# A change to a kernel

A Trainium2 kernel in Tile. Each change is traced through the code before it is run; then its result is given, and at the end why.

## The inputs

The reference program's inputs, by name, type and shape:

~~~text
x: float32 [4, 56, 56, 96]
L0_conv_norm_w: float32 [96]
L0_conv_norm_b: float32 [96]
L0_conv_in_w: float32 [384, 96]
L0_conv_out_w: float32 [96, 192]
L0_conv_ssm_dtw: float32 [4, 192, 12]
L0_conv_ssm_dtb: float32 [4, 192]
L0_conv_ssm_xw: float32 [4, 44, 192]
L0_conv_ssm_Alog: float32 [4, 192, 16]
L0_conv_ssm_D: float32 [4, 192]
L0_conv_dir_w: float32 [4]
L0_conv_norm2_w: float32 [96]
L0_conv_norm2_b: float32 [96]
L0_conv_ffn_w1: float32 [384, 96]
L0_conv_ffn_b1: float32 [384]
L0_conv_ffn_w2: float32 [96, 384]
L0_conv_ffn_b2: float32 [96]
L1_conv_dw_w: float32 [96, 1, 3, 3]
L1_conv_dw_b: float32 [96]
L1_conv_bn1_g: float32 [96]
L1_conv_bn1_b: float32 [96]
L1_conv_bn1_m: float32 [96]
L1_conv_bn1_v: float32 [96]
L1_conv_pw_w: float32 [96, 96]
L1_conv_pw_b: float32 [96]
L1_conv_bn2_g: float32 [96]
L1_conv_bn2_b: float32 [96]
L1_conv_bn2_m: float32 [96]
L1_conv_bn2_v: float32 [96]
L1_conv_ln_g: float32 [96]
L1_conv_ln_b: float32 [96]
L1_conv_in_proj_w: float32 [384, 96]
L1_conv_conv_w: float32 [192, 1, 3, 3]
L1_conv_conv_b: float32 [192]
L1_conv_x_proj_w: float32 [4, 38, 192]
L1_conv_dt_w: float32 [4, 192, 6]
L1_conv_dt_b: float32 [4, 192]
L1_conv_A_logs: float32 [768, 16]
L1_conv_Ds: float32 [768]
L1_conv_out_norm_g: float32 [192]
L1_conv_out_norm_b: float32 [192]
L1_conv_out_proj_w: float32 [96, 192]
L1_conv_fus_w: float32 [96, 192]
L1_conv_fus_b: float32 [96]
L1_conv_fus_ln_g: float32 [96]
L1_conv_fus_ln_b: float32 [96]
L2_attn_Wqkv: float32 [96, 288]
L2_attn_bqkv: float32 [288]
L2_attn_Wff: float32 [96, 96]
L2_attn_bff: float32 [96]
L2_ffn_W1: float32 [384, 96]
L2_ffn_b1: float32 [384]
L2_ffn_W2: float32 [96, 384]
L2_ffn_b2: float32 [96]
L3_attn_Wqkv: float32 [96, 288]
L3_attn_bqkv: float32 [288]
L3_attn_Wff: float32 [96, 96]
L3_attn_bff: float32 [96]
L3_ffn_W1: float32 [384, 96]
L3_ffn_b1: float32 [384]
L3_ffn_W2: float32 [96, 384]
L3_ffn_b2: float32 [96]
~~~

## The kernel

This version passes the check below. Parts that the changes do not touch are left out, as marked.

~~~python
from contextlib import ExitStack
from itertools import chain, cycle
import numpy as np
import concourse.bass as bass
import concourse.tile as tile
from concourse import mybir
from concourse._compat import with_exitstack
from concourse.masks import make_identity
F32 = mybir.dt.float32
F16 = mybir.dt.float16
BF16 = mybir.dt.bfloat16
F8 = mybir.dt.float8e5
AF = mybir.ActivationFunctionType
ALU = mybir.AluOpType
AX = mybir.AxisListType
NB = 4
HS = 56
L = HS * HS
C = 96
DI = 192
NS = 16
NE = 2
NG = 3
NQ = 4
NT = 112
CW = 448
CR = CW // HS
NCW = L // CW
CS = 448
ROW = CS + 2
WIDE = NG * ROW + 2
INNER = slice(2, CS + 2)
NCS = L // CS
RANK = (12, 6)
NW, LATE_NW = 13, 20
NWIN = 5
OWN = ()
OWN_TAIL = ()
SPARE = (0.9, 2.4)
ACT_LIMIT, PE_LIMIT = 4.0, 7.0
BANKS, LATE_BANKS = 2, 4
DEPTH, LATE_DEPTH = 3, 6
WARM, PER_P = 6.8, 1.6
ORDER = (((0, 0), (0, 1), (1, 0), (1, 1)), ((0, 1), (1, 0), (1, 1), (0, 0)))
WD = NE * 128 + NE * C + NE + NE * NQ * NG
EXP_AND_LN = 6
class Cols:
    def __init__(self, rows):
        self.rows, self.parts, self.at, self.n = rows, [], {}, 0
    def add(self, name, a):
        a = np.asarray(a)
        a = a.reshape(a.shape[0], -1)
        if a.shape[0] < self.rows:
            a = np.concatenate([a, np.zeros((self.rows - a.shape[0], a.shape[1]), a.dtype)], 0)
        self.at[name] = (self.n, a.shape[1])
        self.parts.append(a)
        self.n += a.shape[1]
    def array(self):
        return np.ascontiguousarray(np.concatenate(self.parts, 1))
def _in_blocks(w):
    u, z = w[..., :DI], w[..., DI:]
    return np.concatenate([u[..., :128], z[..., :128], u[..., 128:], z[..., 128:]], -1)
def lay_out(i):
    i = {k: np.asarray(v) for k, v in i.items()}
    c96, c128, w96, w128, q96, q128 = Cols(C), Cols(128), Cols(C), Cols(128), Cols(C), Cols(128)
    p0, p1 = "L0_conv_", "L1_conv_"
    for n in ("norm_w", "norm_b", "norm2_w", "norm2_b", "ffn_b2"):
        c96.add("0" + n, i[p0 + n][:, None])
    for n in (
        "dw_b bn1_g bn1_b bn1_m bn1_v pw_b bn2_g bn2_b bn2_m bn2_v ln_g ln_b fus_b fus_ln_g fus_ln_b"
    ).split():
        c96.add("1" + n, i[p1 + n][:, None])
    by_row = lambda w: w.reshape(-1, 32, 3, 3).transpose(2, 1, 0, 3).reshape(C, -1)
    c96.add("1dw_w", by_row(i[p1 + "dw_w"]))
    c96.add("1conv_w", by_row(i[p1 + "conv_w"]))
    for l in "23":
        c96.add(l + "bq", i[f"L{l}_attn_bqkv"][:C, None])
        c96.add(l + "bff", i[f"L{l}_attn_bff"][:, None])
        c96.add(l + "b2", i[f"L{l}_ffn_b2"][:, None])
        c128.add(l + "b1", i[f"L{l}_ffn_b1"].reshape(3, 128).T)
    scan = (
        (i[p0 + "ssm_xw"], i[p0 + "ssm_dtw"], i[p0 + "ssm_dtb"], i[p0 + "ssm_Alog"], i[p0 + "ssm_D"]),
        (
            i[p1 + "x_proj_w"],
            i[p1 + "dt_w"],
            i[p1 + "dt_b"],
            i[p1 + "A_logs"].reshape(4, DI, NS),
            i[p1 + "Ds"].reshape(4, DI),
        ),
    )
    wd = np.zeros((2, 4, 128, WD), np.float32)
    for l, (xw, dw, db, al, dd) in enumerate(scan):
        r = RANK[l]
        for k in range(4):
            t = xw[k].T
            m = np.zeros((128, NE, 2, 64), np.float32)
            cb = np.stack([t[:, r + NS :], t[:, r : r + NS]], -1).reshape(NE, C, 4, NQ, 2)
            m[:C, :, 0, :32] = cb.swapaxes(2, 3).reshape(NE, C, 32).swapaxes(0, 1)
            m[:C, :, 0, 32 : 32 + r] = t[:, :r].reshape(NE, C, r).swapaxes(0, 1)
            m[:, :, 1, :32] = m[:, :, 1, 32:] = m[:, :, 0, :32]
            wt = np.zeros((128, DI), np.float32)
            wt[32 : 32 + r] = dw[k].T
            bias = np.zeros((128, NE), np.float32)
            bias[:C] = db[k].reshape(NE, C).T
            a = al[k].reshape(NE, NG, 32, 4, NQ).transpose(2, 3, 0, 4, 1).reshape(128, -1)
            wd[l, k] = np.concatenate([m.reshape(128, -1), wt, bias, a], 1)
        c128.add(f"{l}D", dd.T.reshape(NE, C, 4).swapaxes(0, 1))
    c128.add("0dir", np.broadcast_to(i[p0 + "dir_w"], (128, 4)))
    c128.add("0b1", i[p0 + "ffn_b1"].reshape(3, 128).T)
    for n, v in (
        ("1conv_b", i[p1 + "conv_b"][:, None]),
        ("1g", i[p1 + "out_norm_g"][:, None]),
        ("1b", i[p1 + "out_norm_b"][:, None]),
    ):
        c128.add(n + "a", v[:128])
        c128.add(n + "b", v[128:])
    w96.add("0in", _in_blocks(i[p0 + "in_w"].T))
    w96.add("1in", _in_blocks(i[p1 + "in_proj_w"].T))
    w96.add("0w1", i[p0 + "ffn_w1"].T)
    w96.add("1pw", i[p1 + "pw_w"])
    f = i[p1 + "fus_w"].T
    w96.add("1fa", f[:C])
    w96.add("1fb", f[C:])
    w96.add("1out", i[p1 + "out_proj_w"])
    w = i[p0 + "out_w"].T
    w128.add("0outa", w[:128])
    w128.add("0outb", w[128:])
    w128.add("0w2", i[p0 + "ffn_w2"].T.reshape(3, 128, C).transpose(1, 0, 2))
    for l in "23":
        w96.add(l + "qkv", i[f"L{l}_attn_Wqkv"])
        w96.add(l + "ff", i[f"L{l}_attn_Wff"])
        q96.add(l + "w1", i[f"L{l}_ffn_W1"].T)
        q128.add(l + "w2", i[f"L{l}_ffn_W2"].T.reshape(3, 128, C).transpose(1, 0, 2))
    bqkv = np.stack([i[f"L{l}_attn_bqkv"] for l in "23"])
    cols = {"c96": c96, "c128": c128, "w96": w96, "w128": w128, "q96": q96, "q128": q128}
    arrays = {"x": np.ascontiguousarray(i["x"]).reshape(NB, L, C), "bqkv": bqkv, "wd": wd}
    arrays.update({k: v.array() for k, v in cols.items()})
    return arrays, {k: v.at for k, v in cols.items()}
class Net:
    def __init__(self, ctx, tc, aps, at, out):
        self.tc, self.nc, self.aps, self.at, self.out = tc, tc.nc, aps, at, out
        pool = lambda name, **kw: ctx.enter_context(tc.tile_pool(name=name, **kw))
        self.const = pool("const", bufs=1)
        self.big = pool("big", bufs=1)
        self.psum = pool("psum", bufs=1, space=bass.MemoryType.PSUM)
        self.dram = pool("dram", bufs=1, space=bass.MemoryType.DRAM)
        self.nw, self.nwin, self.depth, self.banks, self.ring = NW, NWIN, DEPTH, BANKS, None
        self.setup()
        self.dg = None
        self.kept = (0, 0, 0)
        self.ready = set()
        self.live, self.g = [], {}
        self.backlog, self.paced = [0.0, 0.0], False
        self.work, self.tables = 0.0, False
        self.both = self.big.tile([C, NE, L], F32, name="U")
        self.U = [self.both[:, e] for e in range(NE)]
        self.Y = [self.big.tile([C, L], F32, name=f"Y{e}") for e in range(NE)]
        self.wp = pool("work", bufs=2)
        self.scan_pool = ExitStack()
        self.sp = self.scan_pool.enter_context(tc.tile_pool(name="scan", bufs=2))
        self.pool = pool
        d = lambda name, *shape: [self.dram.tile(list(shape), F32, name=f"{name}{i}") for i in range(NB)]
        self.ud, self.zd, self.yd, self.xrd = d("u", DI, L), d("z", DI, L), d("y", DI, L), d("xr", C, L)
        self.xw, self.mw = d("x", C, L + 2 * HS), d("m", DI, L + 2 * HS)
        self.xd, self.md = [[t[:, HS : HS + L] for t in a] for a in (self.xw, self.mw)]
    def late(self):
        self.scan_pool.close()
        self.wp = self.pool("late", bufs=2)
        self.nw, self.nwin, self.depth, self.banks = LATE_NW, LATE_DEPTH + 1, LATE_DEPTH, LATE_BANKS
        tags = (("ps", BANKS), ("da0", 1), ("da1", 1), ("da2", 1), ("pp", 1), ("b", 1), ("y", 1))
        self.ring = cycle([t for t in tags for _ in range(t[1])])
    def ps(self):
        tag, bufs = next(self.ring) if self.ring else ("ps", BANKS)
        return self.psum.tile([128, 512], F32, tag=tag, name=tag, bufs=bufs)
    def w(self, rows=128):
        return self.wp.tile([128, CW], F32, tag="w", name="w", bufs=self.nw)[:rows]
    def par(self, group, name):
        a, n = self.at[group][name]
        return self.tiles[group][:, a : a + n]
    def fold(self, name, w, g=None):
        nc = self.nc
        n = w.shape[1]
        o = self.const.tile([C, n], F32, name=name)
        if g is not None:
            nc.vector.tensor_scalar_mul(o, w, g)
            w = o
        ps = self.ps()
        nc.tensor.matmul(ps[:C, :n], self.avg96, w, start=True, stop=True)
        nc.vector.tensor_tensor(o, w, ps[:C, :n], ALU.subtract)
        return o
    def fold_bias(self, name, w, b, extra=None):
        nc = self.nc
        o = self.const.tile([128, 3], F32, name=name)
        ps = self.ps()
        for m in range(3):
            nc.tensor.matmul(ps[:, m : m + 1], w[:, 128 * m : 128 * m + 128], b, start=True, stop=True)
        if extra is None:
            nc.vector.tensor_copy(o, ps[:, :3])
        else:
            nc.vector.tensor_tensor(o, ps[:, :3], extra, ALU.add)
        return o
    def small(self, name, rows, cols, *terms):
        nc = self.nc
        o = self.const.tile([rows, cols], F32, name=name)
        ps = self.ps()
        for i, (a, b) in enumerate(terms):
            nc.tensor.matmul(ps[:rows, :cols], a, b, start=i == 0, stop=i == len(terms) - 1)
        nc.vector.tensor_copy(o, ps[:rows, :cols])
        return o
    def setup(self):
        nc, tc, const = self.nc, self.tc, self.const
        par = self.par
        self.tiles = {}
        for g in ("c96", "c128", "w128"):
            t = const.tile(list(self.aps[g].shape), F32, name=g)
            nc.scalar.dma_start(t, self.aps[g])
            self.tiles[g] = t
        self.qkv = const.tile([C + 1, 2, 3 * C], F32, name="qkv")
        for n in range(2):
            nc.scalar.dma_start(self.qkv[C : C + 1, n, :], self.aps["bqkv"][n : n + 1, :])
        self.ident = const.tile([128, 128], F32, name="ident")
        make_identity(nc, self.ident)
        self.four = const.tile([128, 32], F32, name="four")
        nc.vector.tensor_reduce(self.four, self.ident.rearrange("p (d s) -> p d s", s=4), AX.X, ALU.add)
        self.three = const.tile([C, 32], F32, name="three")
        nc.vector.tensor_reduce(self.three, self.ident[:C, :C].rearrange("p (y d) -> p d y", y=3), AX.X, ALU.add)
        self.avg96 = const.tile([C, C], F32, name="avg96")
        nc.vector.memset(self.avg96, 1.0 / C)
        self.cen96 = const.tile([C, C], F32, name="cen96")
        nc.vector.tensor_tensor(self.cen96, self.ident[:C, :C], self.avg96, ALU.subtract)
        self.avg192 = const.tile([128, 1], F32, name="avg192")
        nc.vector.memset(self.avg192, 1.0 / DI)
        self.neg192 = const.tile([128, 128], F32, name="neg192")
        nc.vector.memset(self.neg192, -1.0 / DI)
        self.cen192 = const.tile([128, 128], F32, name="cen192")
        nc.vector.tensor_tensor(self.cen192, self.ident, self.neg192, ALU.add)
        self.power = const.tile([128, 4], F32, name="power")
        nc.vector.memset(self.power, -0.5)
        self.eps = {}
        for e in (1e-5, 1e-6):
            self.eps[e] = const.tile([128, 1], F32, name=f"eps{int(1e6 * e + 0.5)}")
            nc.vector.memset(self.eps[e], e)
        self.mask = const.tile([C, 6, 16], F32, name="mask")
# ... lines 244 to 252 left out
        w = const.tile([128, 4], F32, name="wts")
        m = const.tile([128, 1], F32, name="wmax")
# ... lines 255 to 261 left out
        self.cscale = const.tile([128, 4], F32, name="cscale")
# ... lines 263 to 267 left out
        for l in range(2):
            dv = par("c128", f"{l}D")[:C].rearrange("p (e k) -> p e k", e=NE)
            s = const.tile([C, NE], F32, name=f"dsum{l}")
            if l == 0:
                dw = const.tile([C, NE, 4], F32, name="dw")
# ... lines 273 to 275 left out
            g = const.tile([C, NE, C], F32, name=f"skip{l}")
# ... lines 277 to 280 left out
        for n, bias in (("bn1", "1dw_b"), ("bn2", "1pw_b")):
            s = const.tile([C, 1], F32, name=n + "s")
            t = const.tile([C, 1], F32, name=n + "t")
            nc.scalar.activation(s, par("c96", f"1{n}_v"), AF.Sqrt, bias=self.eps[1e-5][:C])
            nc.vector.reciprocal(s, s)
            nc.vector.tensor_tensor(s, s, par("c96", f"1{n}_g"), ALU.mult)
            nc.vector.tensor_tensor(t, par("c96", bias), par("c96", f"1{n}_m"), ALU.subtract)
            nc.vector.tensor_tensor(t, t, s, ALU.mult)
            nc.vector.tensor_tensor(t, t, par("c96", f"1{n}_b"), ALU.add)
            bn[n] = (s, t)
        self.bn1 = bn["bn1"]
        self.w1q = const.tile([C, 2, 3, 128], F8, name="w1q")
        self.w2q = const.tile([128, 2, 3, C], F8, name="w2q")
        self.b1q = const.tile([128, 2, 3], F32, name="b1q")
        self.b2q = const.tile([C, 2], F32, name="b2q")
        with tc.tile_pool(name="stage", bufs=1) as st:
            self.sel = const.tile([128, NQ, 128], BF16, name="sel")
            parts = st.tile([128, 128], F32, name="parts")
# ... lines 299 to 306 left out
            self.minus = const.tile([128, 64], BF16, name="minus")
            nc.vector.tensor_scalar(self.minus[64:], self.ident[64:, 64:], -1.0, None, ALU.mult)
            self.zeros = const.tile([128, 2 * HS], BF16, name="zeros")
            nc.vector.memset(self.zeros, 0.0)
            t = st.tile([C, 2, 3, 128], F32, name="q96")
            nc.scalar.dma_start(t.rearrange("p l m f -> p (l m f)"), self.aps["q96"])
            nc.vector.tensor_copy(self.w1q, t, saturate=False)
            t = st.tile([128, 2, 3, C], F32, name="q128")
            nc.scalar.dma_start(t.rearrange("p l m f -> p (l m f)"), self.aps["q128"])
            nc.vector.tensor_copy(self.w2q, t, saturate=False)
            for n, l in enumerate("23"):
                t = st.tile([128, 3], F8, name="b1s")
                nc.vector.tensor_copy(t, par("c128", l + "b1"), saturate=False)
                nc.vector.tensor_copy(self.b1q[:, n, :], t)
                t = st.tile([C, 1], F8, name="b2s")
                nc.vector.tensor_copy(t, par("c96", l + "b2"), saturate=False)
                nc.vector.tensor_copy(self.b2q[:, n : n + 1], t)
            t = st.tile(list(self.aps["w96"].shape), F32, name="w96")
# ... lines 325 to 337 left out
            self.wff = const.tile([C, 2, C], F32, name="wff")
            self.wqt = const.tile([C, 2, C], F32, name="wqt")
            for n, l in enumerate("23"):
                f = st.tile([C, 3 * C], F32, name="qkvf")
# ... lines 342 to 350 left out
            t = st.tile([C, C], F32, name="pws")
# ... lines 352 to 357 left out
            for n, s in (("a", slice(0, 128)), ("b", slice(128, DI))):
                rows = s.stop - s.start
                y = self.small("wy" + n, rows, C, (out[:, s], par("w96", "1fb")))
                for l, p in ((self.wyg, "1g"), (self.wyb, "1b")):
                    t = const.tile([rows, C], F32, name="w" + p + n)
                    nc.vector.tensor_scalar_mul(t, y, par("c128", p + n)[:rows])
                    l.append(t)
    def in_order(self, a, orient, lo, n):
        a = a.rearrange("p (h w) -> p w h" if orient else "p (h w) -> p h w", w=HS)
        return a[:, lo // HS : (lo + n) // HS, :]
    def pp(self):
        return self.psum.tile([128, 512], F32, tag="pp", name="pp", bufs=1)[:, :CS]
    def project_step(self, ch, e):
        if e == 0:
            ch.ps = self.pp()
        self.nc.tensor.matmul(
            ch.ps.rearrange("p (a b) -> p a b", b=HS), ch.par.wx[:, e],
            self.in_order(self.U[e], ch.orient, ch.c * CS, CS), start=e == 0, stop=e == NE - 1,
        )
    def parameters(self, ch):
        nc, sp = self.nc, self.sp
        if ch.step == 0:
            self.p = p = Step()
            wd = sp.tile([128, WD], F32, name="wd")
# ... lines 382 to 388 left out
            p.na = sp.tile([128, NE, NQ, NG], F32, name="na")
            p.carry = sp.tile([128, NE, NQ, NG], F32, name="carry")
        ch.par = self.p
    def inputs(self, ch):
        if ch.first:
            assert (ch.l, ch.i) in self.ready
            for n in range(NCS)[:: -1 if ch.rev else 1]:
                a = slice(n * CS, (n + 1) * CS)
                for e in range(NE):
                    self.nc.sync.dma_start(self.U[e][:, a], self.ud[ch.i][C * e : C * e + C, a])
    def rows(self, ch):
        nc, sp, p = self.nc, self.sp, ch.par
        if ch.step == 0:
            na = p.na.rearrange("p e q g -> p (e q g)")
            nc.scalar.activation(na, p.alog, AF.Exp)
            nc.scalar.mul(na, na, -1.0)
        ch.cf = sp.tile([128, CS], F32, name="cf", bufs=3)
        if ch.l == 0:
            nc.scalar.activation(ch.cf, ch.ps, AF.Copy, scale=self.cscale[:, ch.k : ch.k + 1])
        else:
            nc.scalar.copy(ch.cf, ch.ps)
    def step_size(self, ch, e):
        rows = slice(32, 32 + RANK[ch.l])
        ch.pd = self.pp()[:C]
        self.nc.tensor.matmul(ch.pd, ch.par.wt[rows, C * e : C * e + C], ch.cf[rows], start=True, stop=True)
    def softplus(self, ch, e):
        scalar = self.nc.scalar
        if e == 0:
            ch.dtc = self.shifted(C, NE, "dtc", 1)
        scalar.activation(ch.dtc[:, e], ch.pd, AF.Exp, bias=ch.par.dtb[:, e : e + 1])
        if e == NE - 1:
            scalar.activation(ch.dtc, ch.dtc, AF.Ln, bias=1.0)
    def shifted(self, rows, n, name, bufs=2):
        t = self.sp.tile([rows, 2 + n * CS], F32, name=name, bufs=bufs)
        return t[:, 2:].rearrange("p (n t) -> p n t", t=CS)
    def times_u(self, ch):
        ch.duc = self.sp.tile([C, NE, CS], F32, name="duc", bufs=1)
        u = self.both.rearrange("p e (h w) -> p e w h" if ch.orient else "p e (h w) -> p e h w", w=HS)
        lo = ch.c * CS // HS
        in_rows = lambda t: t.rearrange("p e (a b) -> p e a b", b=HS)
        self.nc.gpsimd.tensor_tensor(in_rows(ch.duc), in_rows(ch.dtc), u[:, :, lo : lo + CS // HS], ALU.mult)
    def park(self, t):
        d = self.dram.tile([NE, 32, NG, CS], F32, tag="dd", name="dd", bufs=6)
        for g in range(NG):
            self.nc.sync.dma_start(d[:, :, g].rearrange("e d t -> d e t"), t[32 * g : 32 * g + 32])
        return d
    def spread(self, t, d):
        rows = d.rearrange("d g t -> d (g t)").unsqueeze(1).to_broadcast([32, 4, NG * CS])
        self.nc.sync.dma_start(t.rearrange("p g t -> p (g t)"), rows)
    def spread_dt(self, ch, e):
        ch.dt.append(self.sp.tile([128, NG, CS], F32, name="dt"))
        self.spread(ch.dt[e], ch.dtd[e])
    def spread_du(self, ch, e):
        ch.du.append(self.shifted(128, NG, "du"))
        self.spread(ch.du[e], ch.dud[e])
    def groups(self, t, at):
        return t[:, at : at + NG * ROW].rearrange("p (g t) -> p g t", t=ROW)
    def fetch(self, ch, q):
        t = self.sp.tile([128, 2, CS], F32, name="cb", bufs=5)
        rows = ch.cd[8 * q : 8 * q + 8].rearrange("(s k) t -> s (k t)", k=2)
        self.nc.sync.dma_start(
            t.rearrange("p k t -> p (k t)"), rows.unsqueeze(0).to_broadcast([32, 4, 2 * CS])
        )
        ch.cb.append(t)
    def prepare(self, ch, o):
# ... lines 454 to 458 left out
        elif o == -9:
            ch.cd = self.dram.tile([2 * NS, CS], F32, tag="cd", name="cd", bufs=3)
# ... lines 461 to 474 left out
    def prepare_on_scalar(self, ch, o):
        if o == -10:
            self.rows(ch)
        elif o in (-9, -8):
            part = slice(64 if o == -9 else 96, 128)
            self.nc.scalar.copy(ch.cf[part], ch.ps[part])
        elif o in (-7, -6):
            self.softplus(ch, o + 7)
    def on_tensor(self, ch, o):
        for e in self.projected(ch, o):
            self.project_step(ch, e)
        if o in (-10, -9):
            self.less(ch, 64 if o == -10 else 96)
        elif o in (-8, -7):
            self.step_size(ch, o + 8)
    def projected(self, ch, o):
        return () if o not in (-12, -11) else (o + 12,) if not ch.first else (0, 1) if o == -11 else ()
    def less(self, ch, at):
        self.nc.tensor.matmul(
            ch.ps[at:], self.minus[at:, at - 64 :], self.upper(ch.cf[at:]), start=False, stop=True, skip_group_check=True
        )
    def spread_b(self, ch, q):
        ps = self.psum.tile([128, 512], F32, tag="b", name="b", bufs=1)[:, :CS]
        self.nc.tensor.matmul(ps, self.sel[:, q], self.upper(ch.cf), start=True, stop=True)
        return ps
    def upper(self, x):
        return x.bitcast(BF16).rearrange("p (t h) -> p t h", h=2)[:, :, 1]
    def scans(self):
# ... lines 503 to 519 left out
        da = [self.psum.tile([128, 512], F32, name=f"da{g}")[:, : CS + 4] for g in range(NG)]
        for t in da:
            nc.vector.memset(t, 0.0)
        def steps(n):
            return [(ch, n - per * j) for j, ch in enumerate(chunks[max(0, n // per) : n // per + 3], max(0, n // per))]
        def ahead(n):
            for ch, o in steps(n):
                self.on_tensor(ch, o)
# ... lines 528 to 533 left out
        def decay(n, g):
            if n < len(rounds):
                ch, e, q = rounds[n]
                nc.scalar.activation(da[g][:, INNER], ch.dt[e][:, g], AF.Exp, scale=ch.par.na[:, e, q, g : g + 1])
        def column(t, at):
            return t[:, at : at + 2 * ROW + 1 : ROW]
        def carried(n):
            if n < len(rounds):
                ch, e, q = rounds[n]
                hs[n] = sp.tile([128, WIDE], F32, name="h", bufs=3)
                if not ch.step:
                    return
                nc.scalar.copy(column(hs[n], ROW if ch.rev else 1), ch.par.carry[:, e, q])
        def kept(n):
            ch, e, q = rounds[n]
            if ch.step < NCS - 1:
                nc.scalar.copy(ch.par.carry[:, e, q], column(hs[n], 2 if ch.rev else CS + 1))
        def own(n):
            ch, e, q = rounds[n]
            return NQ * e + q in (OWN_TAIL if ch.l and ch.i else OWN)
        hs, bs = {}, {}
        def tokens(t):
            return self.groups(t, 2)[:, :, :CS]
        def begin(n):
            if n < len(rounds):
                ch, e, q = rounds[n]
                bs[n] = self.spread_b(ch, q)
                if not own(n):
                    nc.gpsimd.tensor_tensor(tokens(hs[n])[:, 2], ch.du[e][:, 2], ch.cb[q][:, 1], ALU.mult)
        def products(n):
            ch, e, q = rounds[n]
            for g in range(3 if own(n) else 2):
                nc.vector.tensor_tensor(tokens(hs[n])[:, g], ch.du[e][:, g], bs[n], ALU.mult)
        def scan(n, g):
            ch, e, q = rounds[n]
            c = 1 if ch.step else 0
            way = slice(CS + 1 + c, 1, -1) if ch.rev else slice(2 - c, CS + 2)
            h = hs[n][:, g * ROW :]
            nc.vector.tensor_tensor_scan(h[:, way], da[g][:, way], h[:, way], 0.0, ALU.mult, ALU.add)
# ... lines 573 to 580 left out
        for n, (ch, e, q) in enumerate(rounds):
# ... lines 582 to 611 left out
            hc = sp.tile([128, NG, CS], F32, name="hc", bufs=3)
# ... lines 613 to 621 left out
    def keep_busy(self, q):
        if q:
            self.add_zeros(int(max(0.0, WARM - self.work) + 0.5))
        self.work = 0.0
    def add_zeros(self, n):
        for _ in range(n):
            self.nc.tensor.matmul(self.y[:C], self.zeros[:, :C], self.some, start=False, stop=False)
    def add_up(self, ch, e, q, hc):
        nc = self.nc
        if q == 0:
            self.y = self.psum.tile([128, 512], F32, tag="y", name="y", bufs=1)[:, :CS]
            o = self.y[:C].rearrange("p (a b) -> p a b", b=HS)
            a, w = (self.U[e], self.skip[ch.l][:, e]) if ch.skip else (self.Y[e], self.ident[:C, :C])
            nc.tensor.matmul(o, w, self.in_order(a, ch.orient, ch.c * CS, CS), start=True, stop=False)
            self.add_zeros(2)
        for n, g in enumerate((0, 1, 2, 2)):
            nc.tensor.matmul(
                self.y[32 * n : 32 * n + 32], self.four, hc[:, g], start=n == 3, stop=n == 3 or q == NQ - 1,
            )
    def keep_sums(self, ch, e, q):
        y = self.in_order(self.Y[e], ch.orient, ch.c * CS, CS)
        self.nc.scalar.copy(y, self.y[:C].rearrange("p (a b) -> p a b", b=HS))
        if ch.n < 3:
            return
        s = slice(ch.c * CS, (ch.c + 1) * CS) if ch.orient == 0 else slice(0, L)
        if ch.orient == 0 or ch.last:
            self.nc.sync.dma_start(self.yd[ch.i][C * e : C * e + C, s], self.Y[e][:, s])
        if e == NE - 1:
            self.kept = (ch.l, ch.i, ch.step + 1)
    def factor(self, *x):
        xc = self.ps()[:C, :CW]
        for n, t in enumerate(x):
            self.nc.tensor.matmul(xc, self.cen96, t, start=n == 0, stop=n == len(x) - 1)
        return xc
    def exp_and_ln(self):
        scalar = self.nc.scalar
        scalar.add_instruction(
            mybir.InstLoadActFuncSet(
                name=self.nc.get_next_instruction_name(), engine=mybir.EngineType.Activation, act_func_set_id=EXP_AND_LN
            )
        )
    def squares(self, xc):
        sq = self.w(xc.shape[0])
        self.nc.scalar.activation(sq, xc, AF.Square)
        return sq
    def spread_factor(self, eps, *terms):
        nc = self.nc
        ps = self.ps()
        blocks = [slice(q * NT, (q + 1) * NT) for q in range(4)]
        for q, b in enumerate(blocks):
            for n, (sq, avg) in enumerate(terms):
                nc.tensor.matmul(ps[:NT, q : q + 1], sq[:, b], avg, start=n == 0, stop=n == len(terms) - 1)
        rs = self.wp.tile([NT, 4], F32, name="rs", bufs=12)
        if not self.tables:
            yield "F0 a.3"
            nc.scalar.activation(rs, ps[:NT, :4], AF.Identity, bias=self.eps[eps][:NT])
            nc.gpsimd.tensor_tensor(rs, rs, self.power[:NT], ALU.pow)
            yield "C1 p2.4"
        else:
            yield "F1 a.6"
            nc.scalar.activation(rs, ps[:NT, :4], AF.Ln, bias=self.eps[eps][:NT])
            nc.scalar.activation(rs, rs, AF.Exp, scale=-0.5)
            yield "C1 p2.4"
        ps = self.ps()[:C, :CW]
        for q, b in enumerate(blocks):
            nc.tensor.matmul(
                ps[:, b], rs[:, q : q + 1].to_broadcast([NT, C]), self.ident[:NT, :NT], start=True, stop=True
            )
        return ps
    def normed(self, eps, x, held, out=None):
        xc = self.factor(x)
        yield "F0 a.5"
        sq = self.squares(xc)
        yield "C1 p1"
        f = yield from self.spread_factor(eps, (sq, self.avg96[:, :1]))
        yield f"C{held}"
        out = self.w(C) if out is None else out
        self.nc.vector.tensor_tensor(out, x, f, ALU.mult)
        return out
    def project(self, l, i, xr, s):
# ... lines 702 to 705 left out
        ps = []
# ... lines 707 to 715 left out
        nc.scalar.activation(t[1][:64], ps[1][:64], AF.Identity, bias=b[:64, 2:3])
        yield "C1 p1.3"
        p = self.ps()[:, :CW]
        nc.tensor.matmul(p, self.in_w[l][:, :128], xr, start=True, stop=True)
        yield "F0 a.6"
        nc.sync.dma_start(self.zd[i][:128, s], t[0])
        nc.sync.dma_start(self.zd[i][128:, s], t[1][64:])
        nc.sync.dma_start(d[128:, s], t[1][:64])
        t = self.w()
        nc.scalar.activation(t, p, AF.Identity, bias=b[:, 0:1])
        yield "C0"
        nc.sync.dma_start(d[:128, s], t)
    def get(self, d, rows, s):
        t = self.w(rows)
        self.nc.sync.dma_start(t, d[:, s])
        return t
    def diagonals(self, w):
        t = self.wp.tile([C, 2 * NG, 3, 32], F32, name="dg", bufs=1)
        out = []
        for n in range(w.shape[1] // 3):
            for x in range(3):
                self.nc.gpsimd.tensor_scalar_mul(t[:, n, x], self.three, w[:, 3 * n + x : 3 * n + x + 1])
                yield "F0"
            out.append(t[:, n])
        return out
    def conv(self, diag, parts):
        for n, x in enumerate((1, 0, 2)):
            dx = x - 1
            x0, x1 = max(0, -dx), min(HS, HS - dx)
            for block, win, ps, r0, rows in parts:
                o = ps.rearrange("p (a b) -> p a b", b=HS)
                self.nc.tensor.matmul(
                    o[:, :, x0:x1], diag[block][:, x], win[:, block % 2, r0 : r0 + rows, x0 + dx : x1 + dx],
                    start=n == 0, stop=n == 2,
                )
    def window(self, d, block, c, n=2):
        t = self.wp.tile([C, 2, CR, HS], F32, name="win", bufs=self.nwin)
        rows = d[32 * block : 32 * block + 32 * n].rearrange("(b r) t -> r b t", r=32)
        for y in range(3):
            a = (c * CR + y) * HS
            self.nc.sync.dma_start(
                t[32 * y : 32 * y + 32, :n].rearrange("p b u v -> p b (u v)"), rows[:, :, a : a + CW]
            )
        return t
    def overlap(self, part, n, depth=9, ready=lambda c: True):
        live, c = [], 0
        while live or c < n:
            if self.slot == "C" and c < n and len(self.live) < min(depth, self.depth) and ready(c):
                live.append([part(c), "C0", 0])
                self.live.append(live[-1])
                c += 1
            chosen = []
            for g in live:
                place, *times = g[1].split()
                new = int(place[1:])
                times = {t[0]: float(t[1:]) for t in times}
                act, pe = times.get("a", 0.0), times.get("p", 0.0)
                held = sum(h[2] for h in self.live) - g[2] + new
                if place[0] == self.slot and held <= self.banks and self.room(act, pe):
                    self.spend(act, pe)
                    g[2] = new
                    chosen.append((act, len(chosen), g))
            for act, n_, g in sorted(chosen):
                g[1] = next(g[0], None)
                if g[1] is None:
                    live.remove(g)
                    self.live.remove(g)
            yield
    def spend(self, act, pe):
        self.work += PER_P * pe
        self.backlog = [a + b for a, b in zip(self.backlog, (act, pe))]
    def half_round(self):
        self.backlog = [max(0.0, a - b) for a, b in zip(self.backlog, SPARE)]
    def room(self, act, pe):
        a, p = self.backlog
        return not self.paced or (act == 0 or a + act <= ACT_LIMIT) and (pe == 0 or p + pe <= PE_LIMIT)
    def load(self, i):
        nc = self.nc
        def part(c):
            s = slice(c * CW, (c + 1) * CW)
            t = self.w(NT)[:, : 4 * C].rearrange("q (t c) -> q t c", t=4)
            nc.sync.dma_start(t, self.aps["x"][i, s].rearrange("(t q) c -> q t c", q=NT))
            yield "C0"
            yield "C1 p2.6"
            ps = self.ps()[:C, :CW]
            for q in range(4):
                nc.tensor.transpose(ps[:, q * NT : (q + 1) * NT], t[:, q, :], self.ident[:NT, :NT])
            yield "F0 a.5"
            x = self.w(C)
            nc.scalar.copy(x, ps)
            yield "C1 p1.3"
            nc.sync.dma_start(self.xd[i][:, s], x)
            xr = yield from self.normed(1e-6, x, 0)
            yield from self.project(0, i, xr, s)
        yield from self.overlap(part, NCW)
        self.ready.add((0, i))
    def middle(self, i):
# ... lines 813 to 817 left out
        par = self.par
        w2 = par("w128", "0w2").rearrange("p (m c) -> p m c", m=3)
        def part(c):
            s = slice(c * CW, (c + 1) * CW)
            d, z = self.yd[i], self.zd[i]
            ya, yb, za, zb = self.get(d[:128], 128, s), self.get(d[128:], 64, s), self.get(z[:128], 128, s), self.get(z[128:], 64, s)
            x = self.get(self.xd[i], C, s)
            yield "C0"
            yield "C0"
            nc.gpsimd.tensor_tensor(ya, ya, za, ALU.mult)
            nc.gpsimd.tensor_tensor(yb, yb, zb, ALU.mult)
            yield "C1 p2.6"
            ps = self.ps()[:C, :CW]
            nc.tensor.matmul(ps, par("w128", "0outa"), ya, start=True, stop=False)
            nc.tensor.matmul(ps, par("w128", "0outb")[:64], yb, start=False, stop=True)
            yield "C1 p1.3"
            nc.vector.tensor_tensor(x, x, ps, ALU.add)
            xr = yield from self.normed(1e-6, x, 1)
            g, ps = [], [self.ps()[:, :CW]]
            nc.tensor.matmul(ps[0], self.w1[:, :128], xr, start=True, stop=True)
            yield "F0 a3.2"
            g.append(self.w())
            nc.scalar.activation(g[0], ps[0], AF.Gelu, bias=self.b1[:, :1])
            self.exp_and_ln()
            yield "C2 p2.6"
            for m in (1, 2):
                ps.append(self.ps()[:, :CW])
                nc.tensor.matmul(ps[m], self.w1[:, m * 128 : (m + 1) * 128], xr, start=True, stop=True)
            yield "F0 a3.8"
            for m in (1, 2):
                g.append(self.w())
                nc.scalar.activation(g[m], ps[m], AF.Gelu, bias=self.b1[:, m : m + 1])
            self.exp_and_ln()
            yield "C1 p3.9"
            ps = self.ps()[:C, :CW]
            for m in range(3):
                nc.tensor.matmul(ps, w2[:, m, :], g[m], start=m == 0, stop=m == 2)
            yield "C1 p1.3"
            nc.vector.scalar_tensor_tensor(x, ps, par("c96", "0ffn_b2"), x, ALU.add, ALU.add)
            nc.sync.dma_start(self.xd[i][:, s], x)
            xr = yield from self.normed(1e-5, x, 0)
            yield from self.project(1, i, xr, s)
        yield from self.overlap(part, NCW)
        if self.dg is None:
            self.dg = yield from self.run(self.diagonals(par("c96", "1conv_w")))
        dg = self.dg
        def convolve(c):
            s = slice(c * CW, (c + 1) * CW)
            wins = [self.window(self.mw[i], n, c) for n in (0, 2)]
            yield "C0"
            yield "C1 p4"
            ps = self.ps()[:, :CW]
            self.conv(dg, [(n, wins[n // 2], ps[32 * n : 32 * n + 32], 0, CR) for n in range(4)])
            win = self.window(self.mw[i], 4, c)
            yield "F0 a3.2"
            t = self.w()
            nc.scalar.activation(t, ps, AF.Silu, bias=par("c128", "1conv_ba"))
            self.exp_and_ln()
            yield "C1 p2"
            ps = self.ps()
            o = [ps[64 * h : 64 * h + 64, : CW // 2] for h in range(2)]
            self.conv(
                dg,
                [(4 + n, win, o[h][32 * n : 32 * n + 32], h * CR // 2, CR // 2) for h in range(2) for n in range(2)],
            )
            nc.sync.dma_start(self.ud[i][:128, s], t)
            yield "F0 a3.4"
            t = self.w(64)
            for h in range(2):
                nc.scalar.activation(
                    t[:, h * CW // 2 : (h + 1) * CW // 2], o[h], AF.Silu, bias=par("c128", "1conv_bb")[:64]
                )
            self.exp_and_ln()
            yield "C0"
            nc.sync.dma_start(self.ud[i][128:, s], t)
        yield from self.overlap(convolve, NCW, 2)
        self.ready.add((1, i))
    def run(self, part):
        got = []
        def whole(_):
            yield "C1"
            got.append((yield from part))
        yield from self.overlap(whole, 1)
        return got[0]
    def fuse(self, i):
        nc = self.nc
        par = self.par
        if len(self.dg) > NG:
            self.dg = yield from self.run(self.diagonals(par("c96", "1dw_w")))
        dg = self.dg
        def part(c):
            s = slice(c * CW, (c + 1) * CW)
            d, z = self.yd[i], self.zd[i]
            za, zb = self.get(z[:128], 128, s), self.get(z[128:], 64, s)
            wins = [self.window(self.xw[i], n, c, min(2, NG - n)) for n in (0, 2)]
            yield "C0"
            yield "C1 p4"
            ps = self.ps()[:C, :CW]
            self.conv(dg, [(n, wins[n // 2], ps[32 * n : 32 * n + 32], 0, CR) for n in range(NG)])
            ya, yb = self.get(d[:128], 128, s), self.get(d[128:], 64, s)
            yield "F0 a.7"
            fo = self.w(C)
            nc.scalar.activation(fo, ps, AF.Relu, bias=self.bn1[1], scale=self.bn1[0])
            yield "C1 p3.9"
            ps = self.ps()[:C, :CW]
            nc.tensor.matmul(ps, self.wc, fo, start=True, stop=False)
            nc.tensor.matmul(ps, self.wyb[0], za, start=False, stop=False)
            nc.tensor.matmul(ps, self.wyb[1], zb, start=False, stop=True)
            yield "F0 a.6"
            nc.scalar.activation(fo, ps, AF.Identity, bias=self.bf)
            yield "C1 p2.6"
            pa = self.ps()[:, :CW]
            nc.tensor.matmul(pa, self.cen192, ya, start=True, stop=False)
            nc.tensor.matmul(pa, self.neg192[:64], yb, start=False, stop=True)
            yield "F1 a.5"
            sa = self.squares(pa)
            yield "C1 p2.6"
            nc.vector.tensor_tensor(za, za, pa, ALU.mult)
            pb = self.ps()[:64, :CW]
            nc.tensor.matmul(pb, self.neg192[:, :64], ya, start=True, stop=False)
            nc.tensor.matmul(pb, self.cen192[:64, :64], yb, start=False, stop=True)
            yield "F1 a.5"
            nc.scalar.activation(yb, pb, AF.Square)
            yield "C1 p1.5"
            nc.vector.tensor_tensor(zb, zb, pb, ALU.mult)
            f = yield from self.spread_factor(1e-5, (sa, self.avg192), (yb, self.avg192[:64]))
            yield "F0 a.5"
            rs = self.w(C)
            nc.scalar.copy(rs, f)
            yield "C1 p2.6"
            ps = self.ps()[:C, :CW]
            nc.tensor.matmul(ps, self.wyg[0], za, start=True, stop=False)
            nc.tensor.matmul(ps, self.wyg[1], zb, start=False, stop=True)
            yield "C1 p2.6"
            nc.vector.tensor_tensor(rs, rs, ps, ALU.mult)
            xc = self.factor(fo, rs)
            yield "F0 a1.1"
            sq = self.squares(xc)
            nc.scalar.activation(fo, xc, AF.Copy, scale=par("c96", "1fus_ln_g"))
            yield "C1 p1"
            f = yield from self.spread_factor(1e-5, (sq, self.avg96[:, :1]))
            yield "C1"
            nc.vector.tensor_tensor(fo, fo, f, ALU.mult)
            x = self.get(self.xd[i], C, s)
            yield "C0"
            nc.gpsimd.tensor_tensor(x, fo, x, ALU.add)
            yield "F0 a.5"
            nc.scalar.activation(x, x, AF.Identity, bias=par("c96", "1fus_ln_b"))
            yield "C1 p1.3"
            nc.sync.dma_start(self.md[i][:C, s], x)
            yield from self.gram(0, i, c, x, s)
        yield from self.overlap(part, NCW, ready=lambda c: self.kept >= (1, i, c + 1))
    def attend(self, i):
        nc = self.nc
        par = self.par
        for n in range(2):
            wq, bq = yield from self.run(self.attention(n, self.g.pop(i)))
            def ffn(c):
                s = slice(c * CW, (c + 1) * CW)
                d = self.md[i][:C]
                x, xr = self.get(d, C, s), self.get(self.xrd[i], C, s)
                yield "C0"
                yield "C1 p1.3"
                ps = self.ps()[:C, :CW]
                nc.tensor.matmul(ps, wq, xr, start=True, stop=True)
                yield "C1 p1.3"
                nc.vector.scalar_tensor_tensor(x, ps, bq, x, ALU.add, ALU.add)
                xc = self.factor(x)
# ... lines 986 to 988 left out
                nc.scalar.copy(xs, xc)
                yield "C1 p1"
                f = yield from self.spread_factor(1e-5, (sq, self.avg96[:, :1]))
                yield "C1 p.6"
                xq = self.wp.tile([C, CW], F8, name="xq", bufs=self.depth)
                nc.vector.tensor_tensor(xq, xs, f, ALU.mult, saturate=False)
                hq = self.wp.tile([128, 3, CW], F8, name="hq", bufs=self.depth)
                def relu(m, ps):
                    h = self.wp.tile([128, CW], F16, name="h", bufs=2)
                    nc.scalar.copy(h, ps)
                    nc.scalar.activation(h, h, AF.Relu, bias=self.b1q[:, n, m : m + 1])
                    nc.scalar.activation(hq[:, m], h, AF.Copy, saturate=False)
# ... lines 1001 to 1017 left out
                y = self.wp.tile([C, CW], F16, name="yq", bufs=self.depth - 1)
# ... lines 1019 to 1039 left out
    def gram(self, n, i, c, x, s):
        nc = self.nc
        xr = self.wp.tile([C + 1, CW], F32, name="xra", bufs=self.depth)
# ... lines 1043 to 1046 left out
        ps = self.ps()
# ... lines 1048 to 1053 left out
        ps = self.ps()[:m, :m]
        for q in range(4):
            a = t[:NT, q * m : (q + 1) * m]
            nc.tensor.matmul(ps, a, a, start=q == 0, stop=q == 3)
        yield "C0"
        if c == 0:
            self.g[i] = self.wp.tile([m, m], F32, name="gram", bufs=3)
# ... lines 1061 to 1063 left out
    def attention(self, n, g):
        nc = self.nc
        m = C + 1
        def step(rows, *terms):
            ps = self.ps()[:rows, :C]
            nc.tensor.matmul(ps, *terms, start=True, stop=True)
            o = self.wp.tile([m, C], F32, tag="at", name="at", bufs=2)[:rows]
            return ps, o
        ps, gv = step(m, g, self.qkv[:, n, 2 * C :])
        yield "C1"
        nc.vector.tensor_copy(gv, ps)
        ps, kv = step(C, gv, self.qkv[:, n, C : 2 * C])
        yield "C1"
        nc.vector.tensor_tensor(kv, ps, self.mask.rearrange("p a b -> p (a b)"), ALU.mult)
        ps, p = step(C, kv, self.wff[:, n])
# ... lines 1079 to 1081 left out
        ps = self.ps()[:C, :1]
        nc.tensor.matmul(ps, p, self.par("c96", l + "bq"), start=True, stop=True)
        yield "C1"
        bq = self.wp.tile([C, 1], F32, name="bq", bufs=2)
        nc.vector.tensor_tensor(bq, ps, self.par("c96", l + "bff"), ALU.add)
        ps, _ = step(C, self.wqt[:, n], p)
        yield "C0"
        wq = self.wp.tile([C, C], F32, name="wq", bufs=2)
        nc.vector.tensor_copy(wq, ps)
# ... lines 1091 to 1094 left out
def tile_net(ctx: ExitStack, tc: tile.TileContext, aps, at, out):
    net = Net(ctx, tc, aps, at, out)
    def go_on(lanes):
        return [lane for lane in lanes if next(lane, lane) is not lane]
    def alone(lanes):
        net.slot, net.paced = "C", False
        while lanes:
            lanes = go_on(lanes)
            net.slot = "CF"[net.slot == "C"]
    alone([net.load(0)])
    beside = [
        [net.load(1), net.load(2), net.load(3)], [net.middle(0)], [net.middle(1)], [net.middle(2)], [net.middle(3)],
        [net.fuse(0), net.attend(0)], [net.fuse(1), net.attend(1)], [net.fuse(2), net.attend(2)],
    ]
    rounds = 4 * NCS * NE * NQ
    E = mybir.EngineType
    with tc.manual_schedule(engines={E.PE, E.Activation, E.DVE, E.Pool}):
        net.exp_and_ln()
        lanes = []
        for slot, n, r in net.scans():
            p, u = divmod(n, rounds)
            net.slot, net.paced = slot, True
            if slot == "C" and u == 2 and p < 8:
                assert p > 5 or not lanes
                lanes.append(chain(*beside[p]))
                if p == 7:
                    lanes.insert(0, chain(net.fuse(3), net.attend(3)))
            if n > 1 and p < 8:
                lanes = go_on(lanes)
    net.late()
    alone(lanes)
def kernel(**inputs):
    import concourse.bacc as _bacc
    from concourse.bass_utils import run_bass_kernel_spmd as _run
    shape, dtype = inputs["x"].shape, inputs["x"].dtype
    data, at = lay_out(inputs)
    nc = _bacc.Bacc("TRN2", target_bir_lowering=False, num_devices=1, dynamic_dma_scratch_size=4096)
    arrays, aps = {}, {}
    for name, a in data.items():
        arrays[f"in_{name}_dram"] = a
        aps[name] = nc.dram_tensor(
            f"in_{name}_dram", a.shape, mybir.dt.from_np(a.dtype), kind="ExternalInput"
        ).ap()
    out = nc.dram_tensor("out_0_dram", (NB, L, C), mybir.dt.from_np(dtype), kind="ExternalOutput").ap()
    with tile.TileContext(nc) as tc:
        tile_net(tc, aps, at, out)
    r = _run(nc, [arrays], core_ids=[0])
    return r.results[0]["out_0_dram"].reshape(shape)
~~~

## The check

Each version is built for the chip and then run in the instruction-level simulator with its race detector on. The run must end, and the outputs must be finite and agree with the reference within bounds. A version can fail by a data race, a semaphore race, a deadlock, NaN or inf, wrong values, a read of memory that it has not written, or a refusal by the build. The simulator fills memory that was never written with NaN and refuses most reads of bytes that still belong to an earlier tile. Tile gives a tile its slot at its first write; tiles of one tag take their slots in the order in which the code first writes them, while other ready work may be reordered; a deadlock over slots is found when the kernel is built.

## Change 1, to the kernel above

~~~diff
--- before.py
+++ after.py
@@ -71,8 +71,7 @@
     ).split():
         c96.add("1" + n, i[p1 + n][:, None])
     by_row = lambda w: w.reshape(-1, 32, 3, 3).transpose(2, 1, 0, 3).reshape(C, -1)
-    c96.add("1dw_w", by_row(i[p1 + "dw_w"]))
-    c96.add("1conv_w", by_row(i[p1 + "conv_w"]))
+    c96.add("1conv_w", by_row(np.concatenate([np.reshape(i[p1 + n], (-1, 9)) for n in ("conv_w", "dw_w")])))
     for l in "23":
         c96.add(l + "bq", i[f"L{l}_attn_bqkv"][:C, None])
         c96.add(l + "bff", i[f"L{l}_attn_bff"][:, None])
@@ -161,6 +160,7 @@
         self.pool = pool
         d = lambda name, *shape: [self.dram.tile(list(shape), F32, name=f"{name}{i}") for i in range(NB)]
         self.ud, self.zd, self.yd, self.xrd = d("u", DI, L), d("z", DI, L), d("y", DI, L), d("xr", C, L)
+        self.fd = d("f", C, L)
         self.xw, self.mw = d("x", C, L + 2 * HS), d("m", DI, L + 2 * HS)
         self.xd, self.md = [[t[:, HS : HS + L] for t in a] for a in (self.xw, self.mw)]
     def late(self):
@@ -730,7 +730,7 @@
         self.nc.sync.dma_start(t, d[:, s])
         return t
     def diagonals(self, w):
-        t = self.wp.tile([C, 2 * NG, 3, 32], F32, name="dg", bufs=1)
+        t = self.wp.tile([C, 3 * NG, 3, 32], F32, name="dg", bufs=1)
         out = []
         for n in range(w.shape[1] // 3):
             for x in range(3):
@@ -745,7 +745,7 @@
             for block, win, ps, r0, rows in parts:
                 o = ps.rearrange("p (a b) -> p a b", b=HS)
                 self.nc.tensor.matmul(
-                    o[:, :, x0:x1], diag[block][:, x], win[:, block % 2, r0 : r0 + rows, x0 + dx : x1 + dx],
+                    o[:, :, x0:x1], diag[block][:, x], win[:, r0 : r0 + rows, x0 + dx : x1 + dx],
                     start=n == 0, stop=n == 2,
                 )
     def window(self, d, block, c, n=2):
@@ -867,7 +867,7 @@
             yield "C0"
             yield "C1 p4"
             ps = self.ps()[:, :CW]
-            self.conv(dg, [(n, wins[n // 2], ps[32 * n : 32 * n + 32], 0, CR) for n in range(4)])
+            self.conv(dg, [(n, wins[n // 2][:, n % 2], ps[32 * n : 32 * n + 32], 0, CR) for n in range(4)])
             win = self.window(self.mw[i], 4, c)
             yield "F0 a3.2"
             t = self.w()
@@ -878,7 +878,7 @@
             o = [ps[64 * h : 64 * h + 64, : CW // 2] for h in range(2)]
             self.conv(
                 dg,
-                [(4 + n, win, o[h][32 * n : 32 * n + 32], h * CR // 2, CR // 2) for h in range(2) for n in range(2)],
+                [(4 + n, win[:, n], o[h][32 * n : 32 * n + 32], h * CR // 2, CR // 2) for h in range(2) for n in range(2)],
             )
             nc.sync.dma_start(self.ud[i][:128, s], t)
             yield "F0 a3.4"
@@ -899,22 +899,18 @@
             got.append((yield from part))
         yield from self.overlap(whole, 1)
         return got[0]
-    def fuse(self, i):
-        nc = self.nc
-        par = self.par
-        if len(self.dg) > NG:
-            self.dg = yield from self.run(self.diagonals(par("c96", "1dw_w")))
-        dg = self.dg
+    def branch(self, i):
+        nc = self.nc
         def part(c):
             s = slice(c * CW, (c + 1) * CW)
-            d, z = self.yd[i], self.zd[i]
+            z = self.zd[i]
+            wins = [self.window(self.xw[i], n, c, min(2, NG - n)) for n in (0, 2)]
             za, zb = self.get(z[:128], 128, s), self.get(z[128:], 64, s)
-            wins = [self.window(self.xw[i], n, c, min(2, NG - n)) for n in (0, 2)]
             yield "C0"
             yield "C1 p4"
             ps = self.ps()[:C, :CW]
-            self.conv(dg, [(n, wins[n // 2], ps[32 * n : 32 * n + 32], 0, CR) for n in range(NG)])
-            ya, yb = self.get(d[:128], 128, s), self.get(d[128:], 64, s)
+            parts = [(2 * NG + n, wins[n // 2][:, n % 2], ps[32 * n : 32 * n + 32], 0, CR) for n in range(NG)]
+            self.conv(self.dg, parts)
             yield "F0 a.7"
             fo = self.w(C)
             nc.scalar.activation(fo, ps, AF.Relu, bias=self.bn1[1], scale=self.bn1[0])
@@ -925,6 +921,18 @@
             nc.tensor.matmul(ps, self.wyb[1], zb, start=False, stop=True)
             yield "F0 a.6"
             nc.scalar.activation(fo, ps, AF.Identity, bias=self.bf)
+            yield "C0"
+            nc.sync.dma_start(self.fd[i][:, s], fo)
+        yield from self.overlap(part, NCW, 2)
+    def fuse(self, i):
+        nc = self.nc
+        par = self.par
+        def part(c):
+            s = slice(c * CW, (c + 1) * CW)
+            d, z = self.yd[i], self.zd[i]
+            za, zb = self.get(z[:128], 128, s), self.get(z[128:], 64, s)
+            ya, yb = self.get(d[:128], 128, s), self.get(d[128:], 64, s)
+            yield "C0"
             yield "C1 p2.6"
             pa = self.ps()[:, :CW]
             nc.tensor.matmul(pa, self.cen192, ya, start=True, stop=False)
@@ -940,6 +948,7 @@
             nc.scalar.activation(yb, pb, AF.Square)
             yield "C1 p1.5"
             nc.vector.tensor_tensor(zb, zb, pb, ALU.mult)
+            fo = self.get(self.fd[i], C, s)
             f = yield from self.spread_factor(1e-5, (sa, self.avg192), (yb, self.avg192[:64]))
             yield "F0 a.5"
             rs = self.w(C)
@@ -1103,7 +1112,7 @@
             net.slot = "CF"[net.slot == "C"]
     alone([net.load(0)])
     beside = [
-        [net.load(1), net.load(2), net.load(3)], [net.middle(0)], [net.middle(1)], [net.middle(2)], [net.middle(3)],
+        [net.load(1), net.load(2), net.load(3)], [net.middle(0), net.branch(0)], [net.middle(1), net.branch(1)], [net.middle(2), net.branch(2)], [net.middle(3), net.branch(3)],
         [net.fuse(0), net.attend(0)], [net.fuse(1), net.attend(1)], [net.fuse(2), net.attend(2)],
     ]
     rounds = 4 * NCS * NE * NQ
~~~

### Trace

1. The hunks in order.
 - `lay_out`: one `c96` entry `1conv_w` built from `conv_w` followed by `dw_w`; `1dw_w` goes.
 - `__init__`: four DRAM tiles `fd`, each [96, 3136].
 - `diagonals`: tile `dg` (work pool, bufs=1) has 9 blocks, not 6.
 - `conv`: drops the `block % 2` index.
 - Both `convolve` calls: pass `wins[n // 2][:, n % 2]` and `win[:, n]`.
 - `branch(i)`: holds the old first half of `fuse` (windows, conv, Relu, `wc`/`wyb` matmuls, bias) and stores `fo` to `fd`.
 - `fuse`: fetches za, zb, ya, yb first and `fo` later from `fd`; its diagonals call goes.
 - `beside`: `branch(i)` follows `middle(i)`.

2. Weight packing. `conv_w` reshapes to (192, 9) and `dw_w` to (96, 9), together (288, 9). `by_row` gives (9,32,3,3), transposed to (3,32,9,3), then (96, 27). Old `conv_w` gave 18 columns with blocks 0..5; those stay first. `w.shape[1] // 3` is 9, so `out` has nine entries and dw blocks are 6, 7, 8. `branch` uses `2 * NG + n` = 6, 7, 8. The total stays 9+18 = 27 columns. Neither layer's blocks are mixed.

3. Window indexing. Convolve, blocks 0..3: old `block % 2` is 0,1,0,1, which is `n % 2`. Blocks 4, 5: old 0, 1, now `win[:, n]`. Branch n=0,1,2: window 0 half 0, window 0 half 1, window 1 half 0. The second window has `min(2, NG - 2)` = 1 block, so only half 0 is written, and only half 0 is read. The rhs is [96, 8, 56] before the x slice, matching `o`. Outputs start at partitions 0, 32, 64. No unwritten byte is read.

4. Does a name lack a writer? `self.dg` is built in `middle(0)` before `convolve`, and `branch(0)` is chained after it. `fd[i][:, s]` is written by branch chunk c for all 7 chunks; `fuse(i)` runs at p=5 or later, `branch(3)` at p=4. `self.wc`, `self.wyb`, `self.bf`, `self.bn1` come from setup (partly left out) and were used the same way. `fuse` uses za, zb, ya, yb, fo, rs, x, all assigned. The printed lines contain no other `1dw_w` use.

5. Are the data the same when read earlier? `xw[i]` is last written by `middle`'s `self.xd[i]` store, before `branch(i)` in the chain; `fuse` writes `md`, not `xd`. `zd[i]` for layer 1 is written by `project(1, i, ...)` inside `middle(i)`, and no printed line rewrites it before `fuse(i)`. These are DRAM tiles whose accesses Tile orders; the load of `fo` likewise depends on the store to `fd`. za is multiplied in place in `fuse` only after a fresh load there, while `branch` has consumed its own copy unmodified. The sum `fo + rs*...` is unchanged.

6. Does the schedule assertion `assert p > 5 or not lanes` still hold? There are 224 rounds per p. A middle part takes about 18 rounds, three at a time over seven chunks: roughly 45 to 60. Convolve adds about 25. Branch steps C0, C1, F0, C1, F0, C0 take about four rounds, two at a time: about 16. The first diagonals take 27 F slots. The total is near 130. Branch ACT work is 7*1.3 = 9.1. The margin is wide, though `project`'s first yields and the slot production in `scans` are left out. At p=6 and 7 the assertion is off, and fuse became shorter.

7. Slots of `w`: 13 in the manual phase, at most three live parts, two banks. In new `fuse`, round 0: A fetches 4; round 1: B fetches 4; round 2: A's `pa`, C fetches 4; slot F: A writes `sa`, so 5+4+4 = 13. Round 3: A's `pb` matmuls end ya, leaving 4; B does `pa`; slot F: B's `sa`, 4+5+4 = 13. C waits, since A and B hold both banks. This just fits.

8. Round 4: A runs `fo = self.get(...)` before B frees ya, so 5+5+4 = 14. Does this close a cycle? The fetch waits for a slot, but the next PE matmuls, in `spread_factor`, read `sa` and `yb` and not `fo`; they release two tiles. `fo` is first consumed several rounds later in `factor`. The wait resolves. The old fuse peaked at 6+5+2 = 13, and middle's start gives 3+5+5 = 13.

9. Could two parts do `pa` in one slot, with a third holding four? Then an ACT write of `sa` would be the fourteenth tile. In one lane, once three parts are live, a new part is admitted only after an old one ends; the waiting part already took its bank at the old part's `C0`. With two lanes at p=7, `fuse(3)` is held by `kept` until its last direction, so a lockstep start beside `fuse(2)` is unlikely. `ffn` is partly left out, so this stays a small residue.

10. After `late()`: 20 slots, six parts, four banks. Around round 5 the count in code order is 3+3+4+5+4+4, about 23 to 24. The old order reached 6+5+5+5+2+2 = 25 and ran. Here engines are not manually ordered, and the releasing matmuls (`pb` for ya, `spread_factor` for sa and yb, `wyg` for za and zb) need no new `w` tile, only one of eight PSUM banks. A later fetch can wait for them.

11. Windows: branch holds two per part and two parts, 4 of 5 slots. Its `w` use is za, zb, fo, 6 of 13. Each C1 step takes one bank, released by Relu or Identity on ACT. These two functions already ran under the same table.

12. Space. `dg` grows from 2304 to 3456 bytes, +1152; `c96` does not grow. Printed tiles: big 50176, work about 60800, scan about 88500, const about 22000 with guesses, near 221500 against 224 KiB minus 4096 = 225280. With +1152 it stays inside, but `scans`, `prepare` and setup tiles are partly left out, so the total cannot be formed. The scan pool is freed before `late`, so that phase has room.

13. Weighing. Indexing, ordering and values close. The riskiest new access is the load of `fo` from `fd`, closed by the store in `branch`, which runs at an earlier p. What remains is SBUF space for 1152 bytes and slot tightness of `w` with two lanes. The forecast is a pass, with a build refusal for space or a slot deadlock as the alternatives.

Verdict before the run: it passes the check (chance of passing: 77 in 100).

### Result

The version passed the check. It also gave the right result on a Trainium2 chip.

## Why change 1 passed

A near version deadlocked:

~~~text
DeadlockException: Deadlock detected!
Tile ps_39540 (needed by I-39541, InstMatmult from kernel.py::939) is waiting for a slot of tag 'ps' (without tag= or offset=, a tile's tag is its name) of pool 'psum' (bufs=2); all of that tag's slots are held by ps_39497, ps_39537.
Tile w_39508 (needed by I-39509, InstDMACopy from kernel.py::730) is waiting for a slot of tag 'w' (without tag= or offset=, a tile's tag is its name) of pool 'work' (bufs=13); all of that tag's slots are held by w_39414, w_39416, w_39420, w_39422, w_39456, w_39458, w_39460, w_39462, w_39464, w_39500, w_39502, w_39504, w_39506.
[cut]
~~~

From that version to this one:

~~~diff
--- before.py
+++ after.py
@@ -933,5 +933,4 @@
             za, zb = self.get(z[:128], 128, s), self.get(z[128:], 64, s)
             ya, yb = self.get(d[:128], 128, s), self.get(d[128:], 64, s)
-            fo = self.get(self.fd[i], C, s)
             yield "C0"
             yield "C1 p2.6"
@@ -950,4 +949,5 @@
             yield "C1 p1.5"
             nc.vector.tensor_tensor(zb, zb, pb, ALU.mult)
+            fo = self.get(self.fd[i], C, s)
             f = yield from self.spread_factor(1e-5, (sa, self.avg192), (yb, self.avg192[:64]))
             yield "F0 a.5"
~~~

The tight place is tag `w` of pool `work` (13 slots) in the manual phase. In `fuse`, three parts start one round apart, and A's `pa` is emitted just before C's fetches. With four fetches each, A, B and C hold 12 tiles, and A's `sa` takes the thirteenth. Its square and A's `za` multiply free the bank of `pa`. `fo = self.get(self.fd[i], C, s)` comes after the `pb` work, when `sa` is already placed. If that fetch waits, A's next matmuls read only `sa` and `yb` and release them.

The near version fetched `fo` with the other four. The held tiles fit A four (w_39414, 39416, 39420, 39422), B five (39456 to 39464) and C four (39500 to 39506). A's `ya` was already released, and w_39508, C's `fo`, waits. By the numbering, ps_39497 is likely A's `pa` and ps_39537 A's `pb`; ps_39540 is named at the `pa` matmul, likely B's.

A's `sa` comes later in tag order than w_39508, so the square never runs, `pa` keeps its bank and A's tiles stay held. The deciding rule is given with the check and fits the message: tiles of one tag get slots in the code's order of first writes. The build found the cycle, so nothing reached a chip.

The trace in hindsight. The forecast was right. Step 7 decided it: 12 fetched tiles plus `sa` is 13, then 13 again after `ya` is freed. Step 8 tested the later `fo` fetch, 5+5+4 = 14, and closed it by the matmuls that read `sa` and `yb`. Recounted, both hold. 

Step 6's round totals, step 9's two-lane case ("a small residue"), step 10's "about 23 to 24" and step 12's "near 221500" rest on estimates or left-out lines. The pass settles space, the lane assertion and slot deadlock for this build. Step 13 named the store to `fd` as closing the riskiest access, which settles the data; the slot risk was closed by steps 7 and 8 and by where the fetch stands.

To carry over. When a pipelined part gains a fetch from a shared tag, count the slots of all live parts at the round where the oldest still needs a new tile of that tag to free its PSUM bank. Check that no younger part's fetch stands ahead of that tile with no slot left.
